# A change to a kernel

A Trainium2 kernel in raw Bass. Each change is traced through the code before it is run; then its result is given, and at the end why.

## The inputs

From the reference program:

~~~python
kernel_name = 'mk_vit_tower_cls_d2_tok_img1024_r4_85823e'
~~~

The reference program's inputs, by name, type and shape:

~~~text
x: float32 [8, 256, 64, 2]
cls_tok: float32 [1, 1, 256]
L0_tok_log_dt: float32 [256]
L0_tok_inv_A_real: float32 [256, 64]
L0_tok_A_imag: float32 [256, 64]
L0_tok_B_ri: float32 [256, 64, 2]
L0_attn_W_qkv: float32 [256, 768]
L0_attn_b_qkv: float32 [768]
L0_attn_W_proj: float32 [256, 256]
L0_attn_b_proj: float32 [256]
L0_ffn_Wr: float32 [256, 8]
L0_ffn_W1: float32 [8, 256, 384]
L0_ffn_W2: float32 [8, 384, 256]
L0_ffn_W3: float32 [8, 256, 384]
L1_attn_in_proj_w: float32 [768, 256]
L1_attn_in_proj_b: float32 [768]
L1_attn_out_proj_w: float32 [256, 256]
L1_attn_out_proj_b: float32 [256]
L1_attn_Qp_w: float32 [64, 256]
L1_attn_Qp_b: float32 [64]
L1_attn_Kp_w: float32 [64, 256]
L1_attn_Kp_b: float32 [64]
L1_attn_Vp_w: float32 [256, 256]
L1_attn_Vp_b: float32 [256]
L1_attn_lam: float32 []
L1_attn_ff1_w: float32 [1024, 256]
L1_attn_ff1_b: float32 [1024]
L1_attn_ff2_w: float32 [256, 1024]
L1_attn_ff2_b: float32 [256]
L1_attn_ln1_g: float32 [256]
L1_attn_ln1_b: float32 [256]
L1_attn_ln2_g: float32 [256]
L1_attn_ln2_b: float32 [256]
L1_ffn_w_gate: float32 [704, 256]
L1_ffn_w_up: float32 [704, 256]
L1_ffn_w_down: float32 [256, 704]
~~~

## The kernel

This version passes the check below. Parts that the changes do not touch are left out, as marked.

~~~python
import math
from contextlib import ExitStack
import concourse.bass as bass
from concourse import mybir
ALU = mybir.AluOpType
ACT = mybir.ActivationFunctionType
AX = mybir.AxisListType
F32 = mybir.dt.float32
I32 = mybir.dt.int32
U32 = mybir.dt.uint32
ds = bass.ds
P = 128
BATCH = 8
HID = 256
SEQ = 256
# ... lines 16 to 18 left out
TILES = BATCH * 2 + 1
# ... lines 20 to 24 left out
        self.base, self.before, self.n = 0, 0, 0
    def begin(self):
        self.before, self.n = self.base + self.n, 0
# ... lines 28 to 37 left out
    def wait(self):
        self.eng.wait_ge(self.sem, self.base + self.n)
# ... lines 40 to 58 left out
def accurate_exp(nc, s, x, n, p):
    ts, stt = nc.vector.tensor_scalar, nc.vector.scalar_tensor_tensor
# ... lines 61 to 66 left out
    s(stt(x, p, -LN2_HIGH, x, ALU.mult, ALU.add))
    s.wait()
    s(stt(x, p, -LN2_LOW, x, ALU.mult, ALU.add))
# ... lines 70 to 73 left out
    for k in range(6, 0, -1):
        s(stt(p, p, 1.0 / math.factorial(k), x, ALU.add, ALU.mult))
        s.wait()
    s(stt(x, p, 1.0, n, ALU.add, ALU.mult))
    s.wait()
def tokenizer(nc, mem, io, loads, sem, sb, pb):
# ... lines 80 to 103 left out
    ps = pb("tk_ps", [P, 8, 512])
# ... lines 105 to 122 left out
    with nc.Block() as block:
# ... lines 124 to 260 left out
        def _(dve):
            s = Steps(dve, vst)
            tt, ts, stt = nc.vector.tensor_tensor, nc.vector.tensor_scalar, nc.vector.scalar_tensor_tensor
# ... lines 264 to 266 left out
            s(stt(zr, decay, -0.5, dt, ALU.mult, ALU.mult))
            s(stt(zi, frequency[:, :], 0.5, dt, ALU.mult, ALU.mult))
# ... lines 269 to 284 left out
            s(stt(Q[:, 1, :, 1], zi, 2.0, rden, ALU.mult, ALU.mult))
            s.wait()
            dve.sem_inc(chain, 1)
            def grow(m, j, lo, n, parts):
                hs = slice(lo, lo + n)
# ... lines 290 to 310 left out
            s(stt(W16[:, 1], Q[:, 0, :, 8], 2.0, W[:, 1], ALU.mult, ALU.mult))
# ... lines 312 to 359 left out
        def _(pe):
            def products(k, p, first):
# ... lines 362 to 369 left out
                for i in range(HB // 2):
                    for r in range(2):
                        for j in range(2):
                            for q in range(2):
                                rows = slice(q * NST, (q + 1) * NST)
                                outs = slice((2 * j + q) * NB, (2 * j + q + 1) * NB)
# ... lines 376 to 387 left out
            for g in range(BATCH):
                for a in range(NA):
                    for j in range(2):
                        half = slice(j * HH, (j + 1) * HH)
# ... lines 392 to 394 left out
def aggregate(nc, mem, tiles=range(TILES)):
    for t in tiles:
        nc.vector.bn_aggr(mem["mv"][:, t, :], mem["bn"][:, t, :])
def reciprocal_deviation(nc, pool, mem, s, ranges=(slice(0, TILES),)):
    mv, rstd, mhalf = mem["mv"], mem["rstd"], mem["mhalf"]
    for r in ranges:
        s(nc.gpsimd.tensor_scalar(rstd[:, r], mv[:, r, 1], LN_EPS, None, ALU.add))
        s(nc.gpsimd.memset(mhalf[:, r], -0.5))
    s.wait()
    for r in ranges:
        s(nc.gpsimd.tensor_tensor(rstd[:, r], rstd[:, r], mhalf[:, r], ALU.pow))
    s.wait()
def shift(nc, pool, mem, s, ranges=(slice(0, TILES),)):
    for r in ranges:
        s(nc.gpsimd.tensor_tensor(mem["nmr"][:, r], mem["mv"][:, r, 0], mem["rstd"][:, r], ALU.mult))
    s.wait()
    for r in ranges:
        s(nc.gpsimd.tensor_scalar(mem["nmr"][:, r], mem["nmr"][:, r], -1.0, None, ALU.mult))
    s.wait()
# ... lines 414 to 420 left out
def normalise(nc, mem, t, out):
    h, mv, rstd = mem["h"], mem["mv"], mem["rstd"]
    if isinstance(t, int):
        src, m, r = h[:, t, :], mv[:, t, 0:1], rstd[:, t:t + 1]
    else:
        src, m, r = h[:, ds(t, 1), :], mv[:, ds(t, 1), 0], rstd[:, ds(t, 1)]
# ... lines 427 to 436 left out
def banded_scores(nc, s, S, T):
    tt, stt = nc.vector.tensor_tensor, nc.vector.scalar_tensor_tensor
    s(stt(T[0], T[0], 0.1, T[1], ALU.add, ALU.add))
# ... lines 440 to 445 left out
def banded_attention(nc, mem, w, d, loads, sem, sb, pb):
# ... lines 447 to 457 left out
    S = sb("ba_s", [P, 2, 2, TOK])
# ... lines 459 to 468 left out
    ROWS = 32
    ptm = sb("ba_ptm", [P, 2, BATCH, ROWS])
# ... lines 471 to 473 left out
    ps = pb("ba_ps", [P, 8, 512])
    XB, QB, KB, VB, CB, YB = 0, 1, 3, 5, 6, 7
    names = ("xn_ready", "x_ps", "xt_ready", "xc_ready", "q_ps", "k_ps", "qk_sb", "v_ps", "v_sb", "s_ps",
# ... lines 477 to 481 left out
    FIRST, REST = (slice(0, 2), slice(CLS, TILES)), (slice(2, CLS),)
    with nc.Block() as block:
# ... lines 484 to 494 left out
        def _(pool):
# ... lines 496 to 498 left out
            reciprocal_deviation(nc, pool, mem, s, FIRST)
# ... lines 500 to 510 left out
            for u in range(2):
                front(u, u)
                with_bias(u, u)
                if u == 0:
                    pool.wait_ge(z["stat_rest"], 1)
                    reciprocal_deviation(nc, pool, mem, s, REST)
# ... lines 517 to 528 left out
            reciprocal_deviation(nc, pool, mem, s, (slice(0, CLS),))
        @block.scalar
        def _(act):
# ... lines 532 to 586 left out
            nc.scalar.activation(ptm[:, :, :, :].rearrange("p c b m -> p c (b m)")[:, :, 0:(ROWS + 1) * (BATCH - 1) + 1:ROWS + 1],
# ... lines 588 to 595 left out
        def _(dve):
            s = Steps(dve, z["vst"], 16)
            tt, ts, stt = nc.vector.tensor_tensor, nc.vector.tensor_scalar, nc.vector.scalar_tensor_tensor
            def measure(tiles, done):
                for t in tiles:
                    s(nc.vector.bn_stats(mem["bn"][:, t, :], h[:, t, :]))
                s.wait()
                for t in tiles:
                    s(nc.vector.bn_aggr(mem["mv"][:, t, :], mem["bn"][:, t, :]))
# ... lines 605 to 614 left out
            def values(u):
                dve.wait_ge(z["v_ps"], u + 1)
                tt(v[:, ds(u, 1), :, :] if not isinstance(u, int) else v[:, u],
                   ps[:, VB, :].rearrange("p (c d) -> p c d", c=2), bc(w["bv"][:, :], 1, 2), ALU.add
                   ).then_inc(z["v_sb"], 1)
            def output(u, p):
# ... lines 621 to 624 left out
                for t in range(2):
                    s(stt(on[:, t, :], vc[:, ds(u, 1), :], E[:, p, t, 0:1], ps[:, VB, t * SEQ:(t + 1) * SEQ],
# ... lines 627 to 632 left out
            def add(u, p):
# ... lines 634 to 639 left out
                for t in range(2):
                    s(nc.vector.bn_stats(mem["bn"][:, ds(2 * u + t, 1), :], h[:, ds(2 * u + t, 1), :]))
                s.wait()
            BAND, FINISH = 8, 8
            def body(u, p, first, more):
# ... lines 645 to 654 left out
                if more:
                    values(u + 1)
# ... lines 657 to 661 left out
            nc.vector.tensor_reduce(sel[:, :], ident[:, :].rearrange("p (g m) -> p m g", m=ROWS)[:, 0:BATCH, :], AX.X, ALU.add
# ... lines 663 to 668 left out
            values(0)
# ... lines 670 to 691 left out
            aggregate(nc, mem, range(CLS - 1))
            nc.vector.bn_aggr(mem["mv"][:, CLS - 1, :], mem["bn"][:, CLS - 1, :]).then_inc(z["mv_ready"], 1)
# ... lines 694 to 696 left out
            s(nc.vector.bn_stats(mem["bn"][:, CLS, :], h[:, CLS, :]))
            s.wait()
            aggregate(nc, mem, (CLS,))
        @block.tensor
        def _(pe):
# ... lines 702 to 725 left out
            def values(u, p):
                for t in range(2):
                    for k in range(KC):
                        last = nc.tensor.matmul(ps[:, VB, t * SEQ:(t + 1) * SEQ], xT[:, p, k, 1 + t * P:1 + (t + 1) * P],
                                                w["qkv"][:, k, 2 * SEQ:3 * SEQ],
                                                start=(k == 0), stop=(k == KC - 1))
                last.then_inc(z["v_ps"], 1)
# ... lines 733 to 800 left out
            def body(u, p, first, more):
# ... lines 802 to 814 left out
                values(u + 1, 1 - p)
# ... lines 816 to 823 left out
            values(0, 0)
# ... lines 825 to 833 left out
            for b in range(BATCH):
                for c in range(2):
                    g = ROWS * ((2 * b + c) % 4)
                    last = nc.tensor.matmul(ps[g:g + ROWS, VB, 0:SEQ], ptm[:, c, b, :], v[:, b, c, :],
# ... lines 838 to 868 left out
def routed_experts(nc, mem, w, d, loads, sem, sb, pb):
# ... lines 870 to 882 left out
    before = sb("ex_before", [P, P])
# ... lines 884 to 922 left out
    ps = pb("ex_ps", [P, 8, 512])
# ... lines 924 to 928 left out
    names = ("norm_ready", "pst", "vst", "fetched", "xn_ready", "x_ps", "xs_ready", "lg_ps", "const_ready", "d_ready",
# ... lines 930 to 936 left out
    with nc.Block() as block:
# ... lines 938 to 965 left out
        def _(pool):
# ... lines 967 to 983 left out
            reciprocal_deviation(nc, pool, mem, s, (slice(CLS, TILES),))
            pool.sem_inc(z["norm_ready"], 1)
# ... lines 986 to 1029 left out
        def _(dve):
            tt, ts, stt = nc.vector.tensor_tensor, nc.vector.tensor_scalar, nc.vector.scalar_tensor_tensor
# ... lines 1032 to 1034 left out
            def rows_normalised(u):
                if u == BATCH:
                    dve.wait_ge(z["norm_ready"], 1)
# ... lines 1038 to 1095 left out
            FIRST, REST = slice(0, FULL), slice(FULL, NT)
# ... lines 1097 to 1136 left out
            def other_rows():
                s(nc.vector.tensor_reduce(begin[:, REST], behind[:, REST, :], AX.X, ALU.add))
                s.wait()
                s(stt(begin[:, REST], nth[:, 0:NT - FULL], off[:, 1, 0:1], begin[:, REST], ALU.add, ALU.add))
# ... lines 1141 to 1148 left out
            def packing():
                s(stt(delta[:, :], cum[:, 0:NE], float(P), base[:, :], ALU.mult, ALU.subtract))
                s(stt(jump[:, :], ahead[:, :], -float(FULL), cum[:, 0:NE], ALU.add, ALU.add))
                s(stt(limit[:, :], used[:, :], float(P), base[:, :], ALU.mult, ALU.add))
# ... lines 1153 to 1336 left out
def fused_attention(nc, mem, w, d, loads, sem, sb, pb):
    ident, zt, h = mem["ident"], mem["z"], mem["h"]
    pos_i, share, y_rows = mem["pos_i"], mem["share"], d["y_rows"]
    NH, DH, R, KEEP, FILL = 16, 16, 64, 51, 5
# ... lines 1341 to 1344 left out
    LONG = 16 * TOK
# ... lines 1346 to 1348 left out
    ROWS = 4 * DH
# ... lines 1350 to 1360 left out
    ks = sb("fa_ks", [P, 2, LONG + 1], F32R)
# ... lines 1362 to 1400 left out
    sg = sb("fa_sg", [P, 2])
    sbo = sb("fa_sbo", [P, SEQ])
    dm = sb("fa_dm", [P, KC, NH])
    got = sb("fa_got", [P, 2, 2, SEQ])
    late = got[0:BATCH].rearrange("p t a n -> p (t a n)")
    E2c, WKc, s2c = late[:, 0:W5], late[:, W5:2 * W5], late[:, 2 * W5:2 * W5 + TOK]
    at = sb("fa_at", [P, 2, 2], U32)
    bs, av, dev = sb("fa_bs", [P, 2, 6]), sb("fa_av", [P, 2, 2]), sb("fa_dev", [P, 2, 2])
    v2all = qs[:, 0, 0:BATCH * 2 * SEQ].bitcast(F32).rearrange(
        "p (b c n) -> p b c n", b=BATCH, c=2)
    ps = pb("fa_ps", [P, 8, 512])
    SB, ST, CB, FB = 0, 4, 6, 7
    names = ("norm_ready", "pst", "vst", "vtop", "vfin", "ast", "sig_ready", "w_ready", "wo_ready", "sbo_ps", "sbo_ready", "const_ready",
             "xnc_ready", "xct_ps", "xct_sb", "vc_ps", "vc_ready", "vc_out", "vc_in", "v2c_in", "xn_ready", "zb_ready", "x_ps", "x_taken",
             "q_ps", "q_taken", "k_ps", "k_taken", "qh_ready", "kh_ready", "ql_ready", "kl_ready", "blk_ready", "vblk_ready",
             "q_out", "k_out", "q_in", "k_in", "q2_ps", "q2_taken", "v_ps", "va_taken", "v2_taken", "v2_out", "cq_ps", "mc_ready",
             "pc_ready", "s2row_ready", "s2row_out", "s_ps", "max_done", "nmh_ready", "nms_ready", "mt_ps", "mt_taken", "m_in", "pt_ps",
             "pt_taken", "s2_ps", "m2_ready", "e2_ready", "wk_done", "wk_ready", "wt_ps", "wt_taken", "wc_ps", "wc_taken", "ck_ps",
# ... lines 1419 to 1425 stand in the diff
    TURNED_AT = {0: (0,), 1: (1,), 2: (2, 3), 3: (4,), 4: (5,), 5: (6,), 6: (7, 8), 7: (9,), 8: (10,), 9: (11,), 10: (12,),
                 11: (13,), 12: (14,), 13: (15,)}
    HEADS_AT = {10: (0, 1), 11: (2, 3), 12: (4, 5), 13: (6, 7), 14: (8, 9), 15: (10, 11), 16: (12, 13), 17: (14, 15)}
    MAXES_AT = {11: (0, 1), 12: (2, 3), 13: (4, 5), 14: (6, 7), 15: (8, 9), 16: (10, 11), 17: (12, 13, 14, 15)}
    def bank(j):
        return SB + 2 * (j % 2)
    def staged(eng, body):
        for u in range(BATCH):
            body(u, u % 2, u == 0, u + 1 < BATCH, u + 2 < BATCH, u + 3 < BATCH)
    def slots(strips):
        return strips[:, :, 0:LONG].rearrange("r p (h n) -> r p h n", h=NH)
    def head(j, lo, n):
        return slice(j * TOK + lo, j * TOK + lo + n)
    def group(g):
        return slice(8 * g, 8 * g + 8)
    with nc.Block() as block:
        @block.sync
        def _(sp):
# ... lines 1444 to 1464 left out
            def strips_in(u, p, part, out, read):
# ... lines 1466 to 1475 left out
                else:
                    for i in range(4):
                        sp.dma_start(ks[DH * i:DH * (i + 1), p, 0:LONG].bitcast(F32), src[i // 2]).then_inc(z[read], 16)
            def first_strips_in(part, half):
                cols = slice(half * LONG // 2, (half + 1) * LONG // 2)
                src = d["fa_qk"][part, 0][:, :, NH // 2 * half:NH // 2 * (half + 1), :].rearrange("a d h n -> a d (h n)")
                done = z["half_in"] if half == 0 else z[("q_in", "k_in")[part]]
# ... lines 1483 to 1486 left out
                else:
                    for i in range(4):
                        sp.dma_start(ks[DH * i:DH * (i + 1), 0, cols].bitcast(F32), src[i // 2]).then_inc(done, 16)
# ... lines 1490 to 1498 left out
            def values_out(u, p):
                sp.wait_ge(z["v2_taken"], 2 * u + 2)
# ... lines 1501 to 1524 left out
            def all_class_scores():
                sp.wait_ge(z["s2row_out"], 16 * BATCH)
                sp.wait_ge(z["mixed"], BATCH + 1)
# ... lines 1528 to 1569 left out
            sp.wait_ge(z["vc_out"], 16)
            class_values(0, 0)
            sparse_class_values(0, 0)
            class_scores(0)
            max_rows(0, 0, 0)
            values_out(0, 0)
            for u in range(BATCH):
                body(u, u % 2, u + 1 < BATCH)
            sp.wait_ge(z["fetched"], 16 * len(loads))
        @block.gpsimd
        def _(pool):
            s = Steps(pool, z["pst"])
            g = nc.gpsimd
            def step(ins):
                s(ins)
                s.wait()
# ... lines 1586 to 1600 stand in the diff
                if not isinstance(u, int) or u:
                    pool.wait_ge(z["xn_ready"], u)
                pool.sem_inc(z["pool_go"], 1)
                ps_(g.tensor_scalar(dev[:, 0], av[:, :, 1], LN_EPS, None, ALU.add))
                ps_.wait()
                ps_(g.tensor_tensor(dev[:, 0], dev[:, 0], mem["mhalf"][:, 0:2], ALU.pow))
                ps_.wait()
                ps_(g.tensor_tensor(dev[:, 1], av[:, :, 0], dev[:, 0], ALU.mult))
                ps_.wait()
                pool.sem_inc(z["pool_go"], 1)
# ... lines 1611 to 1619 stand in the diff
            step(g.memset(dm[:, :, :], 1.0))
            step(g.affine_select(out=dm[:, :, :], in_=dm[:, :, :], compare_op=ALU.is_ge, fill=0.0, base=0,
                                 pattern=[[128, KC], [-16, NH]], channel_multiplier=1))
            step(g.affine_select(out=dm[:, :, :], in_=dm[:, :, :], compare_op=ALU.is_ge, fill=0.0, base=15,
                                 pattern=[[-128, KC], [16, NH]], channel_multiplier=-1))
            pool.wait_ge(z["mixed"], 1)
            step(g.memset(mem["mhalf"][:, 0:2], -0.5))
            reciprocal_deviation(nc, pool, mem, s, (slice(CLS, TILES),))
            shift(nc, pool, mem, s, (slice(CLS, TILES),))
            pool.sem_inc(z["normc_ready"], 1)
            deviations(0)
            routed_rows(1)
            def base(u):
                pool.wait_ge(z["xn_ready"], u + 1)
                g.tensor_tensor(zt[:, ds(2 * u, 2), :], xn[:, :, :], bc(sbo[:, :], 1, 2), ALU.add
                                ).then_inc(z["zb_ready"], 1)
# ... lines 1636 to 1671 left out
            def body(u, p, first, more, two, three):
# ... lines 1673 to 1684 left out
                if three:
                    routed_rows(u + 3)
# ... lines 1687 to 1692 left out
            step(g.tensor_scalar(w["o"][:, :, :], w["o"][:, :, :], sg[:, 0:1], None, ALU.mult))
            pool.sem_inc(z["wo_ready"], 1)
            clear_spent(pool, mem)
            pool.wait_ge(z["sbo_ready"], 1)
            base(0)
            pool.wait_ge(z["xnc_ready"], 1)
            step(g.memset(zt[:, CLS, :], 0.0))
            step(g.tensor_tensor(zt[0:BATCH, CLS, :], xnc[0:BATCH, :], sbo[0:BATCH, :], ALU.add))
            step(g.memset(vblk[:, :, :, :], 0.0))
            step(g.tensor_copy(vblk[0:NH, 0, :, DH], ident[0:NH, 0:NH]))
            step(g.tensor_copy(vblk[0:NH, 1, :, DH], ident[0:NH, 0:NH]))
            deviations(1)
            low_maxima(0, 0)
            routed_rows(2)
            low_maxima(0, 1)
# ... lines 1708 to 1713 stand in the diff
            cp(sg[:, 1:2], w["lam"][:, :], ACT.Exp, scale=-1.0).then_inc(z["ast"], 1)
            act.wait_ge(z["const_ready"], 1)
            for p in range(2):
                cp(qs[ROWS:P, p, :], v2c[ROWS:P, 0, 0:1].broadcast_to([P - ROWS, LONG]), ACT.Copy
                   ).then_inc(z["qrows_ready"], 1)
            act.wait_ge(z["normc_ready"], 1)
            normalised(nc, mem, h, CLS, xnc[:, :]).then_inc(z["xnc_ready"], 1)
            def rows(u):
                if not isinstance(u, int) or u:
                    act.wait_ge(z["zb_ready"], u)
                    act.wait_ge(z["x_ps"], u)
                act.wait_ge(z["norm_ready"], u + 1)
                for t in range(2):
                    last = cp(xn[:, t, :], h[:, ds(2 * u + t, 1), :].rearrange("p o n -> p (o n)"), ACT.Identity, bias=dev[:, 1, t:t + 1],
                              scale=dev[:, 0, t:t + 1])
# ... lines 1729 to 1741 left out
                       ).then_inc(z["q_taken"], 1)
            def keys(u):
                if not isinstance(u, int) or u:
                    act.wait_ge(z["kl_ready"], u)
                    act.wait_ge(z["blk_ready"], 2 * u)
                for c in range(KC):
                    act.wait_ge(z["k_ps"], KC * u + c + 1)
                    cp(kf[:, c, :], ps[:, SB + 2 + c, 0:TOK], ACT.Identity, bias=w["bqk"][:, KC + c:KC + c + 1]
                       ).then_inc(z["k_taken"], 1)
            def sparse_operands(u):
                act.wait_ge(z["q2_ps"], 2 * u + 1)
                cp(q2[0:R, :], ps[0:R, SB, 0:TOK], ACT.Identity, bias=w["bq2"][:, 0:1], scale=0.125
                   ).then_inc(z["q2_taken"], 1)
                act.wait_ge(z["q2_ps"], 2 * u + 2)
                cp(k2[0:R, :], ps[0:R, SB + 1, 0:TOK], ACT.Identity, bias=w["bq2"][:, 1:2]).then_inc(z["q2_taken"], 1)
# ... lines 1757 to 1763 stand in the diff
                act.wait_ge(z["mc_ready"], u + 1)
                if not isinstance(u, int) or u:
                    act.wait_ge(z["pt_ps"], u)
                cp(pc[:, :], ps[0:NH, SB, 0:TOK], ACT.Exp, bias=nmc[:, 0:1]).then_inc(z["pc_ready"], 1)
                if not isinstance(u, int) or u:
                    act.wait_ge(z["s2row_out"], 16 * u)
                cp(s2row[:, :], ps[0:1, SB + 1, 0:TOK], ACT.Copy).then_inc(z["s2row_ready"], 1)
                act.wait_ge(z["pc_ready"], u + 1)
                if not isinstance(u, int) or u >= 2:
                    act.wait_ge(z["quad_ps"], QUADS * (u - 1))
                cp(e0T[0:NH, p, SEQ:TOK], pc[:, 0:1], ACT.Copy).then_inc(z["e0_ready"], 1)
            def turned_class_probs(u, p):
                act.wait_ge(z["pt_ps"], u + 1)
                cp(pcT[:, p, :, :], ps[:, FB, 0:2 * NH].rearrange("p (c h) -> p c h", c=2), ACT.Copy
                   ).then_inc(z["pt_taken"], 1)
# ... lines 1779 to 1786 left out
            def probs(u, j):
# ... lines 1788 to 1790 left out
                cp(eT[:, j % 8, :], ps[:, ST + j % 2, :], ACT.Exp).then_inc(z["e_ready"], 1)
# ... lines 1792 to 1797 left out
            def sparse_probs(u):
# ... lines 1799 to 1801 left out
                for t in range(2):
                    last = cp(E2[:, t, 0:TOK], ps[:, ST + t, 0:TOK], ACT.Exp, bias=nm2[:, t:t + 1],
# ... lines 1804 to 1817 left out
            def body(u, p, first, more, two, three):
# ... lines 1819 to 1840 left out
                if more:
                    values(u + 1, 1 - p, 0)
# ... lines 1843 to 1847 left out
                if more:
                    values(u + 1, 1 - p, 1)
# ... lines 1850 to 1875 left out
            values(0, 0, 0)
            values(0, 0, 1)
# ... lines 1878 to 1886 left out
        def _(dve):
            tt, ts, stt = nc.vector.tensor_tensor, nc.vector.tensor_scalar, nc.vector.scalar_tensor_tensor
# ... lines 1889 to 1900 left out
            s(ts(sg[:, 0:1], sg[:, 1:2], 1.0, None, ALU.add))
            s.wait()
            s(nc.vector.reciprocal(sg[:, 0:1], sg[:, 0:1]))
            s.wait()
            s(ts(sg[:, 1:2], sg[:, 0:1], -1.0, 1.0, ALU.mult, ALU.add))
            s.wait()
            dve.sem_inc(z["sig_ready"], 1)
            def mix_class():
                rows = slice(0, BATCH)
                dve.wait_ge(z["got_c"], 32)
                for a in range(2):
                    s(stt(h[rows, CLS, :], xn[rows, a, :], share[rows, a, CLS:TILES], h[rows, CLS, :], ALU.mult, ALU.add))
                    s.wait()
                s(nc.vector.bn_stats(mem["bn"][:, CLS, :], h[:, CLS, :]))
                s.wait()
                nc.vector.bn_aggr(mem["mv"][:, CLS, :], mem["bn"][:, CLS, :]).then_inc(z["mixed"], 1)
            def mix(u, part):
                if part == 0:
                    mx.unit(u)
                    dve.wait_ge(z["got_in"], 64 * (u + 1))
                elif part == 2:
                    if not isinstance(u, int) or u:
                        dve.wait_ge(z["norm_ready"], u)
# ... lines 1924 to 1927 left out
                    return
                mx.wait()
                if part == 3:
                    dve.sem_inc(z["dve_go"], 1)
                    for t in range(2):
                        last = nc.vector.bn_aggr(av[:, t, :], bs[:, t, :])
                    last.then_inc(z["mixed"], 1)
                    mx.end()
                    return
                for t in range(2):
                    tile = ds(2 * u + t, 1)
                    mx(stt(h[:, tile, :], got[:, t, part, :].unsqueeze(1), share[:, part, tile], h[:, tile, :], ALU.mult,
                           ALU.add))
            def mix_all(u):
                for part in range(4):
# ... lines 1943 to 1951 stand in the diff
            s.wait()
            dve.sem_inc(z["const_ready"], 1)
            TOP_STEPS = 2 * (2 * ROUNDS + 1) + 2 * 5
            st = Steps(dve, z["vtop"], TOP_STEPS)
            def high_queries(u, p):
                if not isinstance(u, int) or u:
                    dve.wait_ge(z["q_out"], 64 * u)
                dve.wait_ge(z["q_taken"], KC * (u + 1))
                high_part(nc.vector, qhl[:, 0], qf[:, p]).then_inc(z["qh_ready"], 1)
            def high_keys(u):
                if not isinstance(u, int) or u:
                    dve.wait_ge(z["k_out"], 64 * u)
                dve.wait_ge(z["k_taken"], KC * (u + 1))
                high_part(nc.vector, khl[:, 0], kf[:, :, :]).then_inc(z["kh_ready"], 1)
            def values(u, p, t):
# ... lines 1967 to 1973 stand in the diff
                    dve.wait_ge(z["pc_ready"], u)
                dve.wait_ge(z["cq_ps"], u + 1)
                nc.vector.tensor_reduce(nmc[:, :], ps[0:NH, SB, 0:TOK], AX.X, ALU.max, negate=True
                                        ).then_inc(z["mc_ready"], 1)
            def head_max(u, j):
                if j == 0 and (not isinstance(u, int) or u):
                    dve.wait_ge(z["ck_ps"], u)
                    dve.wait_ge(z["nms_ready"], 2 * u)
                dve.wait_ge(z["s_ps"], N * u + j + 1)
                b = bank(j)
                nc.vector.tensor_reduce(nm[:, :, j], ps[:, b:b + 2, 0:TOK], AX.X, ALU.max, negate=True
                                        ).then_inc(z["max_done"], 1)
            def high_maxima(u, k):
                if not isinstance(u, int) or u:
                    dve.wait_ge(z["mt_ps"], 2 * u + k - 1)
                dve.wait_ge(z["max_done"], N * u + 8 * k + 8)
                high_part(nc.vector, nms[:, :, k, 0], nm[:, :, group(k)]).then_inc(z["nmh_ready"], 1)
            def sparse_max(u):
# ... lines 1992 to 1994 left out
                nc.vector.tensor_reduce(nm2[:, :], ps[:, ST:ST + 2, 0:TOK], AX.X, ALU.max, negate=True
# ... lines 1996 to 2008 left out
            def kept_weights(s, src, dst, total, keptv, rv, om):
                s(stt(dst, dst, -1.5, src, ALU.is_lt, ALU.mult))
# ... lines 2011 to 2013 left out
                s(stt(keptv, total, 1e-9, keptv, ALU.mult, ALU.add))
# ... lines 2015 to 2025 left out
            def keep_weights(u, t):
                kept_weights(st, E2[:, t, 0:TOK], WK[:, t, 0:TOK], sums2[:, t:t + 1], kept[:, t:t + 1], r2[:, t:t + 1],
                             sg[:, 1:2])
# ... lines 2029 to 2039 left out
            def statistics(u):
                dve.wait_ge(z["z_added"], u + 1)
                for t in range(2):
                    nc.vector.bn_stats(mem["bn"][:, ds(2 * u + t, 1), :], zt[:, ds(2 * u + t, 1), :]
# ... lines 2044 to 2050 left out
            def class_row_weights():
                dve.wait_ge(z["e2c_ready"], 1)
                B8 = slice(0, BATCH)
                for r in range(ROUNDS):
                    keep_round(s, r, E2c[:, :], WKc[:, :], top[B8, :], rep[B8, :])
                kept_weights(s, E2c[:, 0:TOK], WKc[:, 0:TOK], sums2c[:, 0:1], kept[B8, 0:1], r2c[:, 0:1], sg[B8, 1:2])
# ... lines 2057 to 2065 left out
            def body(u, p, first, more, two, three):
                st.unit(u)
                rounds = iter([(t, r) for t in range(2) for r in range(ROUNDS)])
                for sl in range(SLOTS):
# ... lines 2070 to 2072 left out
                        high_queries(u + 1, 1 - p)
                    if sl == 1 and two:
                        mix(u + 2, 1)
                    if sl == 1 and more:
                        high_keys(u + 1)
                    if sl in (5, 6) and two:
                        mix(u + 2, sl - 3)
                    if sl == 6 and not first:
                        add_attention(u - 1)
                    if sl == 7 and not first:
                        statistics(u - 1)
                    if sl == 8 and more:
                        class_max(u + 1)
                    elif sl == 8:
                        class_row_max()
                    if sl == 8 and more:
# ... lines 2089 to 2097 stand in the diff
                                sparse_max(u + 1)
                    for _ in range(ROUNDS_AT.get(sl, 0)):
                        t, r = next(rounds)
                        keep(u, t, r)
                        if r == ROUNDS - 1:
                            keep_weights(u, t)
                if not more:
                    class_row_weights()
                shares(u)
                st.end()
# ... lines 2108 to 2117 stand in the diff
               ).then_inc(z["vc_ready"], 1)
# ... lines 2119 to 2124 stand in the diff
                    high_maxima(0, j // 8)
                if j == 9:
                    sparse_max(0)
# ... lines 2128 to 2133 stand in the diff
            s(tt(zt[0:BATCH, CLS, :], zt[0:BATCH, CLS, :], ps[0:BATCH, SB + 2, 0:SEQ], ALU.add))
            s.wait()
            s(nc.vector.bn_stats(mem["bn"][:, CLS, :], zt[:, CLS, :]))
            s.wait()
            dve.wait_ge(z["vfin"], 2 * BATCH)
            aggregate(nc, mem, range(2 * BATCH - 2, TILES))
        @block.tensor
        def _(pe):
            mm = nc.tensor.matmul
            def turn_rows(u):
                pe.wait_ge(z["xn_ready"], u + 1)
                if not isinstance(u, int) or u:
                    pe.wait_ge(z["mt_taken"], 2 * u - 1)
                for k in range(KC):
                    for t in range(2):
                        last = nc.tensor.transpose(ps[:, FB, k * 2 * P + t * P:k * 2 * P + (t + 1) * P],
# ... lines 2150 to 2168 left out
            def values(u, t):
                if t == 0 and isinstance(u, int) and u == 0:
                    pe.wait_ge(z["x_taken"], 1)
                elif t == 0 and isinstance(u, int) and u == 1:
                    pe.wait_ge(z["e0_ready"], 2)
                elif t == 0:
                    pe.wait_ge(z["z_added"], u - 1)
                else:
                    pe.wait_ge(z["va_taken"], 2 * u + 1)
                    pe.wait_ge(z["v2_taken"], 2 * u + 1)
                for k in range(KC):
                    last = mm(ps[:, FB, :], xT[:, k, 1 + t * P:1 + (t + 1) * P], w["v"][:, k, :], start=(k == 0),
                              stop=(k == KC - 1))
                last.then_inc(z["v_ps"], 1)
            def class_query(u):
                pe.wait_ge(z["q2_taken"], 2 * u + 2)
                pe.wait_ge(z["blk_ready"], 2 * u + 2)
                for c in range(KC):
                    mm(ps[0:NH, SB, 0:TOK], qblk[:, c, :], kf[:, c, :], start=(c == 0), stop=(c == KC - 1))
                mm(ps[0:1, SB + 1, 0:TOK], q2[0:R, 0:1], k2[0:R, :], start=True, stop=True).then_inc(z["cq_ps"], 1)
            def head_scores(u, p, j):
                by_halves = isinstance(u, int) and u == 0
                if by_halves and j == 0:
                    pe.wait_ge(z["half_in"], 96)
# ... lines 2193 to 2195 left out
                if j == 0:
                    pe.wait_ge(z["k_taken"], KC * (u + 1))
                    if isinstance(u, int) and u == 0:
                        pe.wait_ge(z["const_ready"], 2)
                        pe.wait_ge(z["qrows_ready"], 2)
# ... lines 2201 to 2205 left out
                for t in range(2):
                    last = mm(ps[:, b + t, 0:WID], qs[0:TOPS, p, head(j, 1 + t * P, P)], ks[0:TOPS, p, head(j, 0, WID)],
                              start=True, stop=True)
                last.then_inc(z["s_ps"], 1)
            def sparse_scores(u):
                if isinstance(u, int) and u == 0:
                    pe.wait_ge(z["sbo_ready"], 1)
# ... lines 2213 to 2215 left out
                for t in range(2):
                    last = mm(ps[:, ST + t, 0:TOK], q2[:, 1 + t * P:1 + (t + 1) * P], k2[:, :], start=True, stop=True)
                last.then_inc(z["s2_ps"], 1)
            def turn_class_probs(u):
                pe.wait_ge(z["pc_ready"], u + 1)
                pe.wait_ge(z["va_taken"], 2 * u + 2)
                pe.wait_ge(z["v2_taken"], 2 * u + 2)
# ... lines 2223 to 2249 left out
            def turned_scores(u, p, j):
# ... lines 2251 to 2258 left out
                for c in range(2):
                    last = mm(ps[:, ST + j % 2, c * SEQ:(c + 1) * SEQ], ks[:, p, head(j, 1 + c * P, P)],
# ... lines 2261 to 2297 left out
            def project(u, p, done=False):
# ... lines 2299 to 2303 left out
                pe.wait_ge(z["v2_taken"], 2 * u + 2)
                pe.wait_ge(z["v2c_in"], 16 * (u + 1))
                for t in range(2):
                    dst, cols = ps[:, FB, t * SEQ:(t + 1) * SEQ], slice(t * P, (t + 1) * P)
# ... lines 2308 to 2327 left out
            def body(u, p, first, more, two, three):
                for sl in range(SLOTS):
# ... lines 2330 to 2344 left out
                    if sl == 8 and more:
                        class_query(u + 1)
                    if sl in (8, 10) and more:
                        values(u + 1, (sl - 8) // 2)
# ... lines 2349 to 2359 left out
                        for j in HEADS_AT.get(sl, ()):
                            head_scores(u + 1, 1 - p, j)
                            if j == 9:
                                sparse_scores(u + 1)
                    if sl == 17 and two:
                        turn_rows(u + 2)
            pe.wait_ge(z["xnc_ready"], 1)
            for k in range(KC):
                last = nc.tensor.transpose(ps[:, CB, k * BATCH:(k + 1) * BATCH], xnc[0:BATCH, k * P:(k + 1) * P],
                                           ident[0:BATCH, 0:BATCH])
            last.then_inc(z["xct_ps"], 1)
            turn_rows(0)
            projected(0, 0, "q_ps")
            projected(0, 1, "k_ps")
            sparse_operands(0)
# ... lines 2375 to 2388 stand in the diff
                if j == 9:
                    sparse_scores(0)
                    turn_maxima(0, 0, True)
            turn_rows(1)
            staged(pe, body)
            project(BATCH - 1, 1, True)
            pe.wait_ge(z["cc_ready"], BATCH)
            for c in range(QUADS):
                last = mm(ps[0:BATCH, SB + 2, 0:SEQ], ccT[:, c, :], w["o"][:, c, :], start=False, stop=(c == QUADS - 1))
            last.then_inc(z["yc_ps"], 1)
def feed_forward(nc, mem, w, weights, own, loads, sem, sb, pb):
    h, zt, ident, mv, bn = mem["h"], mem["z"], mem["ident"], mem["mv"], mem["bn"]
    FF = 1024
    NF = FF // P
    x = sb("ff_x", [P, 2, SEQ])
    xT = sb("ff_xT", [P, 2, KC, P])
# ... lines 2405 to 2415 left out
    ps = pb("ff_ps", [P, 8, 512])
    XB, HB, YB = 0, 2, 6
    names = ("norm_ready", "xn_ready", "x_ps", "xt_ready", "xb_ready", "hid_ps", "hid_ready", "y_ps", "ag_ready",
# ... lines 2419 to 2425 left out
        return min(max(u - 1, 0), PARTS) if isinstance(u, int) else u - 1
    def part(u):
        return raw[:, (u - 1) * NB:u * NB, :] if isinstance(u, int) else raw[:, ds((u - 1) * NB, NB), :]
    with nc.Block() as block:
        @block.sync
        def _(sp):
            sp.dma_start(*own[-1]).then_inc(z["columns_in"], 16)
            for name, (dst, src) in zip(("f1_in", "f2_in"), weights):
                sp.dma_start(dst, src).then_inc(z[name], 16)
            for dst, src in own[:-1]:
                sp.dma_start(dst, src).then_inc(z["own_in"], 16)
            for dst, src in loads:
                sp.dma_start(dst, src).then_inc(z["fetched"], 16)
            if loads:
                sp.wait_ge(z["fetched"], 16 * len(loads))
# ... lines 2441 to 2450 stand in the diff
            s.wait()
            def with_bias(u, p):
                pool.wait_ge(z["xn_ready"], u + 1)
                if not isinstance(u, int) or u >= 2:
                    pool.wait_ge(z["y_read"], u - 1)
                s(nc.gpsimd.tensor_tensor(xb[:, p, :], x[:, p, :], w["g1"][:, :], ALU.mult))
                s.wait()
                nc.gpsimd.tensor_tensor(xb[:, p, :], xb[:, p, :], w["c2"][:, :], ALU.add).then_inc(z["xb_ready"], 1)
            def held(u, p):
                if not isinstance(u, int) or u >= 2:
                    pool.wait_ge(z["h_done"], u - 1)
                nc.gpsimd.tensor_tensor(hb[:, p, :], tile_of(h, u), w["b2"][:, :], ALU.add
                                        ).then_inc(z["hb_ready"], 1)
            def body(u, p):
                s.base, s.n = s.before + 3 * u + ROUNDED * parts_before(u), 0
                if not isinstance(u, int) or u + 1 < TILES:
# ... lines 2467 to 2492 left out
        def _(act):
# ... lines 2494 to 2498 left out
            def turned(u, p):
                act.wait_ge(z["x_ps"], u + 1)
                for k in range(KC):
                    last = nc.scalar.activation(xT[:, p, k, :], ps[:, XB + p, k * P:(k + 1) * P], ACT.Identity,
                                                bias=w["gb1"][:, 1, k:k + 1], scale=w["gb1"][:, 0, k:k + 1])
                last.then_inc(z["xt_ready"], 1)
            def hidden(u, p):
                act.wait_ge(z["hid_ps"], u + 1)
                for f in range(NF):
                    nc.scalar.activation(hid[:, p, f, :], ps[:, HB + 2 * p + f // 4, (f % 4) * P:(f % 4 + 1) * P],
                                         ACT.Relu, bias=w["c1"][:, f:f + 1]).then_inc(z["hid_ready"], 1)
            def body(u, p, first, more):
                if not isinstance(u, int) or u + 2 < TILES:
                    centred(u + 2, p)
                if more:
# ... lines 2514 to 2523 stand in the diff
            hidden(0, 0)
            pipelined(act, TILES, body)
        @block.vector
        def _(dve):
            s = Steps(dve, z["vst"])
            tt, stt = nc.vector.tensor_tensor, nc.vector.scalar_tensor_tensor
            def finish(u, p):
                dve.wait_ge(z["dev_ready"], u + 1)
                dve.wait_ge(z["hb_ready"], u + 1)
                y = ps[:, YB + p, 0:SEQ]
                s(stt(y, y, ag[:, p, 0:1], w["g2"][:, :], ALU.subtract, ALU.mult))
                s.wait()
                s(stt(tile_of(h, u), y, dev[:, p:p + 1], hb[:, p, :], ALU.mult, ALU.add))
                s.wait()
                dve.sem_inc(z["h_done"], 1)
                s(nc.vector.bn_stats(tile_of(bn, u), tile_of(h, u)))
            def sums(u, p):
# ... lines 2541 to 2549 left out
                s(nc.vector.bn_aggr(ag[:, p, :], st[:, p, :]))
# ... lines 2551 to 2572 left out
            aggregate(nc, mem)
# ... lines 2574 to 2639 left out
def quantised_ffn(nc, mem, w, out, sem, sb, pb):
# ... lines 2641 to 2661 left out
    ps = pb("qf_ps", [P, 8, 512])
# ... lines 2663 to 2667 left out
    names = ("norm_ready", "xn_ready", "vst", "pst", "wt_ps", "wt_act", "wt_dve", "xg_ready", "xq_ready", "x_ps",
# ... lines 2669 to 2698 left out
    with nc.Block() as block:
# ... lines 2700 to 2709 left out
        def _(pool):
            s = Steps(pool, z["pst"])
            for some in (slice(0, 2), slice(2, TILES)):
                reciprocal_deviation(nc, pool, mem, s, (some,))
                shift(nc, pool, mem, s, (some,))
                pool.sem_inc(z["norm_ready"], 1)
# ... lines 2716 to 2736 left out
        def _(act):
# ... lines 2738 to 2742 left out
            act.wait_ge(z["norm_ready"], 1)
            centred(0, 0)
            centred(1, 1)
            act.wait_ge(z["norm_ready"], 2)
# ... lines 2747 to 2783 left out
        def _(dve):
# ... lines 2785 to 2824 left out
            def both_grids(u, p):
                xs, xts, xms = blocks(x[:, p, :]), blocks(xt[:, p, :]), blocks(xm[:, p, :])
                hs, hts, hms = blocks(hid[:, :]), blocks(ht[:, p, :]), blocks(hm[:, p, :])
                stt = nc.vector.scalar_tensor_tensor
# ... lines 2829 to 2845 left out
                x_shares = s(stt(xts, xs, 1.0 - 2.0 ** -24, bc(xiv, 2, BLK), ALU.mult, ALU.mult))
# ... lines 2847 to 2853 left out
                h_shares = s(stt(hts, hs, 1.0 - 2.0 ** -24, bc(hiv, 2, BLK), ALU.mult, ALU.mult))
# ... lines 2855 to 2957 left out
def vision_tower(nc, d, out):
    with ExitStack() as top:
# ... lines 2960 to 2975 left out
        mem = {"h": keep("h", [P, TILES, SEQ]), "ident": keep("ident", [P, P]),
               "mv": keep("mv", [P, TILES, 2]), "bn": keep("bn", [P, TILES, 6]),
# ... lines 2978 to 2980 left out
        wf = {"qk": keep("wf_qk", [P, KC, 2 * SEQ]), "qk2": keep("wf_qk2", [P, KC, P]),
# ... lines 2982 to 2984 left out
              "bo": keep("wf_bo", [P, SEQ]), "lam": keep("wf_lam", [P, 1])}
        load_f = [(wf["qk"][:, :, :], d["qk"].rearrange("(k p) n -> p k n", p=P)),
# ... lines 2987 to 2992 left out
                  (wf["bo"][:, :], d["L1_attn_out_proj_b"].partition_broadcast(P)),
# ... lines 2994 to 3041 left out
def layouts(inputs):
    import numpy as np
    a = {k: np.asarray(v) for k, v in inputs.items()}
    mixed = np.arange(P).reshape(2, 8, 8).transpose(1, 0, 2).reshape(P)
    def by_state(v):
        return np.ascontiguousarray(v.reshape(2, P, NST)[:, mixed].transpose(0, 2, 1).reshape(P, P))
# ... lines 3048 to 3059 left out
    d = {"qk": turned(in_w[:2 * SEQ]), "b_in": turned(in_b[:2 * SEQ].reshape(2 * KC, P)),
# ... lines 3061 to 3069 left out
         "x": np.ascontiguousarray(a["x"].reshape(BATCH, 2, P, NST, 2)[:, :, mixed].transpose(4, 1, 3, 0, 2)
                                   .reshape(2, P, BATCH, P)),
         "L0_tok_B_ri": np.stack([by_state(a["L0_tok_B_ri"][:, :, r]) for r in range(2)]),
         "L0_tok_log_dt": np.ascontiguousarray(a["L0_tok_log_dt"].reshape(2, P)[:, mixed].reshape(-1)),
# ... lines 3074 to 3099 left out
~~~

## The check

Each version is built for the chip and then run in the instruction-level simulator with its race detector on. The run must end, and the outputs must be finite and agree with the reference within bounds. A version can fail by a data race, a semaphore race, a deadlock, NaN or inf, wrong values, a read of memory that it has not written, or a refusal by the build. The simulator fills memory that was never written with NaN and refuses most reads of bytes that still belong to an earlier tile. The race detector takes semaphore waits and drains, with what follows from them, as order. Queue order serves between TensorE's matmuls and transposes, except in the row-tile case below; on another engine it does not order a compute instruction's write after an earlier compute instruction's read, whatever the distance. It also counts as data races, when nothing orders them, two engines on one PSUM bank and 32-partition quadrant, reads included; two matmuls from different row tiles of one tiling mode into one bank and quadrant; and two Pool instructions in which different Q7 cores both read or both write the same 16 partitions, the cores being counted from each operand's start partition. A wait on an engine's compute instruction covers its earlier compute instructions. Most reads of SBUF or PSUM bytes last written under another tensor's name are refused, padding included.

## Change 1, to the kernel above

~~~diff
--- before.py
+++ after.py
@@ -1419,7 +1419,7 @@
              "e0_ready", "st_ps", "e_ready", "quad_ps", "cx_taken", "sm_out", "sm_in", "rs_ready", "rs_out",
              "rsb_in", "cn_ready", "cc_ready", "proj_ps", "z_added", "fetched", "s2c_in", "m2c_ready", "e2c_ready", "wkc_ready",
              "wct_ps", "wcm_ready", "v2_in", "yc_ps", "dve_go", "pool_go", "pe_go",
-             "at_ready", "qrows_ready", "half_in", "got_c", "got_in", "vcomb", "mixed", "pnorm", "normc_ready")
+             "at_ready", "early_stats", "qrows_ready", "half_in", "got_c", "got_in", "vcomb", "mixed", "pnorm", "normc_ready")
     z = {n: sem("fa_" + n, n in ("got_c", "got_in")) for n in names}
     ROUNDS_AT = {0: 2, 2: 2, 3: 2, 4: 2, 5: 2, 6: 1, 7: 2, 8: 1}
     SLOTS = 18
@@ -1586,15 +1586,19 @@
             def gather(out, index, done):
                 g.indirect_dma_start(out=out, out_offset=None, in_=y_rows[:, :],
                                      in_offset=bass.IndirectOffsetOnAxis(ap=index, axis=0)).then_inc(z[done], 16)
-            def routed_rows(u):
+            def routed_index(u):
                 if not isinstance(u, int) or u:
                     pool.wait_ge(z["mixed"], u + 1)
                 g.tensor_copy(at[:, :, :], pos_i[:, :, ds(2 * u, 2)]).then_inc(z["at_ready"], 1)
+            def routed_gathers(u):
                 pool.wait_ge(z["at_ready"], u + 1)
                 pool.sem_inc(z["pool_go"], 1)
                 for t in range(2):
                     for a in range(2):
                         gather(got[:, t, a, :], at[:, a, t:t + 1], "got_in")
+            def routed_rows(u):
+                routed_index(u)
+                routed_gathers(u)
             def deviations(u):
                 ps_.unit(u)
                 pool.wait_ge(z["mixed"], u + 2)
@@ -1611,9 +1615,10 @@
                 g.tensor_scalar(dev[:, 1], dev[:, 1], -1.0, None, ALU.mult).then_inc(z["norm_ready"], 1)
                 ps_.end()
             ps_ = Steps(pool, z["pnorm"], 3)
+            routed_index(0)
             for a in range(2):
                 gather(xn[0:BATCH, a, :], pos_i[0:BATCH, a, CLS:TILES], "got_c")
-            routed_rows(0)
+            routed_gathers(0)
             step(g.tensor_scalar(w["bqk"][:, 0:KC], w["bqk"][:, 0:KC], 0.25, None, ALU.mult))
             step(g.tensor_scalar(w["bq2"][:, 0:1], w["bq2"][:, 0:1], 0.125, None, ALU.mult))
             pool.sem_inc(z["w_ready"], 1)
@@ -1708,6 +1713,9 @@
             class_values(0, 0)
             staged(pool, body)
             shared_context(BATCH - 1, 1)
+            pool.wait_ge(z["early_stats"], 1)
+            reciprocal_deviation(nc, pool, mem, s, (slice(0, 2 * BATCH - 2),))
+            shift(nc, pool, mem, s, (slice(0, 2 * BATCH - 2),))
         @block.scalar
         def _(act):
             cp = nc.scalar.activation
@@ -1757,7 +1765,7 @@
             def values(u, p, t):
                 if t == 0 and (not isinstance(u, int) or u >= 2):
                     act.wait_ge(z["quad_ps"], QUADS * (u - 1))
-                act.wait_ge(z["v_ps"], 2 * u + t + 1)
+                act.wait_ge(z["v2_taken"], 2 * u + t + 1)
                 cp(v[:, p, t, :, 0:DH], ps[:, FB, 0:SEQ].rearrange("p (h d) -> p h d", h=NH), ACT.Copy
                    ).then_inc(z["va_taken"], 1)
             def class_probs(u, p):
@@ -1943,9 +1951,10 @@
                     mix(u, part)
             mx = Steps(dve, z["vcomb"], 6)
             mix_class()
+            s(nc.vector.memset(ks[ROWS:P, 0, :].bitcast(F32), 1.0))
             mix_all(0)
             s(nc.vector.memset(v[:, :, :, :, DH:STRIP], 0.0))
-            s(nc.vector.memset(ks[ROWS:P, :, :].bitcast(F32), 1.0))
+            s(nc.vector.memset(ks[ROWS:P, 1, :].bitcast(F32), 1.0))
             s.wait()
             s(nc.vector.memset(v[:, :, :, :, DH:DH + 1], 1.0))
             s(nc.vector.memset(ks[0:ROWS, :, LONG:LONG + 1].bitcast(F32), 0.0))
@@ -1967,7 +1976,7 @@
                 if t == 0 and (not isinstance(u, int) or u >= 2):
                     dve.wait_ge(z["proj_ps"], u - 1)
                     dve.wait_ge(z["v2_out"], 16 * (u - 1))
-                dve.wait_ge(z["va_taken"], 2 * u + t + 1)
+                dve.wait_ge(z["v_ps"], 2 * u + t + 1)
                 tt(v2[:, p, t, :], ps[:, FB, SEQ:2 * SEQ], w["bv2"][:, :], ALU.add).then_inc(z["v2_taken"], 1)
             def class_max(u):
                 if not isinstance(u, int) or u:
@@ -2089,9 +2098,9 @@
                         values(u + 1, 1 - p, 0)
                     if more:
                         for j in MAXES_AT.get(sl, ()):
+                            if j == 0:
+                                values(u + 1, 1 - p, 1)
                             head_max(u + 1, j)
-                            if j == 1:
-                                values(u + 1, 1 - p, 1)
                             if j % 8 == 7:
                                 high_maxima(u + 1, j // 8)
                             if j == 9:
@@ -2108,10 +2117,6 @@
             high_queries(0, 0)
             high_keys(0)
             mix_all(1)
-            dve.wait_ge(z["sbo_ps"], 1)
-            s(stt(sbo[:, :], w["bo"][:, :], sg[:, 0:1], ps[:, ST + 1, 0:SEQ], ALU.mult, ALU.add))
-            s.wait()
-            dve.sem_inc(z["sbo_ready"], 1)
             dve.wait_ge(z["vc_ps"], 1)
             nc.vector.tensor_copy(vc8[:, 0:SEQ], ps[0:BATCH, ST, 0:SEQ]).then_inc(z["vc_ready"], 1)
             tt(vc8[:, SEQ:2 * SEQ], ps[0:BATCH, ST, SEQ:2 * SEQ], w["bv2"][0:BATCH, :], ALU.add
@@ -2119,6 +2124,10 @@
             values(0, 0, 0)
             values(0, 0, 1)
             class_max(0)
+            dve.wait_ge(z["sbo_ps"], 1)
+            s(stt(sbo[:, :], w["bo"][:, :], sg[:, 0:1], ps[:, ST + 1, 0:SEQ], ALU.mult, ALU.add))
+            s.wait()
+            dve.sem_inc(z["sbo_ready"], 1)
             for j in range(N):
                 head_max(0, j)
                 if j % 8 == 7:
@@ -2128,6 +2137,7 @@
             staged(dve, body)
             dve.wait_ge(z["vfin"], 2 * BATCH - 2)
             aggregate(nc, mem, range(2 * BATCH - 2))
+            dve.sem_inc(z["early_stats"], 1)
             add_attention(BATCH - 1)
             statistics(BATCH - 1)
             dve.wait_ge(z["yc_ps"], 1)
@@ -2375,14 +2385,14 @@
             for k in range(KC):
                 last = mm(ps[0:BATCH, ST, :], xTc[:, k, :], w["v"][:, k, :], start=(k == 0), stop=(k == KC - 1))
             last.then_inc(z["vc_ps"], 1)
+            values(0, 0)
+            values(0, 1)
+            class_query(0)
             pe.wait_ge(z["wo_ready"], 1)
             for c in range(QUADS):
                 last = mm(ps[:, ST + 1, 0:SEQ], w["bvs"][:, c:c + 1].broadcast_to([P, P]), w["o"][:, c, :], start=(c == 0),
                           stop=(c == QUADS - 1))
             last.then_inc(z["sbo_ps"], 1)
-            values(0, 0)
-            values(0, 1)
-            class_query(0)
             turn_class_probs(0)
             for j in range(N):
                 head_scores(0, 0, j)
@@ -2441,10 +2451,9 @@
         @block.gpsimd
         def _(pool):
             s = Steps(pool, z["pst"])
-            for some in (slice(0, 2), slice(2, TILES)):
-                reciprocal_deviation(nc, pool, mem, s, (some,))
-                shift(nc, pool, mem, s, (some,))
-                pool.sem_inc(z["norm_ready"], 1)
+            reciprocal_deviation(nc, pool, mem, s, (slice(2 * BATCH - 2, TILES),))
+            shift(nc, pool, mem, s, (slice(2 * BATCH - 2, TILES),))
+            pool.sem_inc(z["norm_ready"], 1)
             clear_spent(pool, mem)
             pool.wait_ge(z["own_in"], 16 * len(own) - 16)
             s(nc.gpsimd.tensor_tensor(w["c2"][:, :], w["c2"][:, :], w["b1"][:, :], ALU.add))
@@ -2514,10 +2523,9 @@
                     hidden(u + 1, 1 - p)
                 if not isinstance(u, int) or u + 2 < TILES:
                     turned(u + 2, p)
-            act.wait_ge(z["norm_ready"], 1)
             centred(0, 0)
             centred(1, 1)
-            act.wait_ge(z["norm_ready"], 2)
+            act.wait_ge(z["norm_ready"], 1)
             act.wait_ge(z["columns_in"], 16)
             turned(0, 0)
             turned(1, 1)
~~~

### Trace

1. Hunks in order.
   - `names` gains `early_stats`.
   - Pool's `routed_rows` splits into `routed_index` (`at`, `at_ready`) and `routed_gathers` (`got`, `pool_go`). Index 0 moves ahead of the class gathers into `xn`.
   - The Pool tail waits on `early_stats`, then writes `rstd`, `mhalf`, `nmr` for tiles 0..13 from `mv`.
   - ACT `values` waits on `v2_taken`, and DVE `values` on `v_ps` (bank FB = 7).
   - The `ks` memset is split by p.
   - `values(u+1,1-p,1)` runs before `head_max(u+1,0)`.
   - The DVE `sbo` step moves behind `class_max(0)`.
   - DVE increments `early_stats` after `aggregate(range(14))`.
   - PE issues `values(0,*)` and `class_query(0)` before the `sbo` matmuls (bank ST+1 = 5).
   - Feed-forward computes deviations only for tiles 14..16, and its `norm_ready` now ends at 1.

2. Index split. For u = 0 `routed_index` waits on nothing and copies `pos_i` into `at` with `at_ready` += 1. The class gathers read `pos_i` and do not touch `at`. `routed_gathers(0)` then does `pool.wait_ge(z["at_ready"], 1)` before any gather reads `at`. For u = 1..7 `routed_rows` calls both parts in the old order, with `mixed` ≥ u+1 still in front of the rewrite of `at`. The order holds.

3. Bank FB handover. Does anything now let ACT and DVE read bank 7 together? PE `values(0,0)` ends with `v_ps` = 1. DVE waits for 1, reads columns 256..511 and raises `v2_taken` to 1. ACT waits for 1, reads columns 0..255 and raises `va_taken` to 1. PE `values(0,1)` waits for both at 1. For t = 1 all three counts are 2, and in unit 7 they reach 16. `turn_class_probs` waits for `va_taken` and `v2_taken` at 2u+2, so a reader that finishes last is still covered before FB is reused there. `project` names `v2_taken`, and ACT's later read is covered by the earlier `va_taken` wait on the same PE queue. The chain is serial, with the two readers swapped.

4. Overwriting `v2` and `v`. DVE keeps `proj_ps` and `v2_out` in front of its t = 0 write, and ACT keeps `quad_ps`. Those guards did not depend on which engine read first.

5. Could the earlier `values(u+1,1-p,1)` block DVE? It sits at slot 11, before `head_max(u+1,0)`. PE issues `values(u+1,1)` at slot 10 and `head_scores` j = 0 also at slot 10. That `values` call needs only `va_taken` and `v2_taken` at 2(u+1)+1, from the t = 0 halves; DVE issues its half at slot 8. The ACT call order around it is partly left out, but its new wait is met by DVE slot 8, which needs only `v_ps`. No cycle is visible.

6. Prologue order. PE now needs `blk_ready` ≥ 2 in `class_query(0)` before it reaches the `sbo` matmuls, while Pool blocks at `pool.wait_ge(z["sbo_ready"], 1)`. Would Pool supply `blk_ready` only after that wait? The Pool lines from `step(g.tensor_scalar(w["o"]...` down to `staged(pool, body)` are printed, and none of them builds the block for u = 0. So that increment comes from the left-out lines before `wo_ready` or from another engine. `q2_taken` comes from ACT. DVE `class_max(0)` needs `cq_ps`, which precedes the `sbo` matmuls, and only then does DVE wait for `sbo_ps`. PE's `turn_class_probs(0)` needs `pc_ready` from ACT, which does not wait on `sbo` in any printed line. No deadlock shows.

7. Bank ST+1 in the prologue. The `sbo` matmuls write bank 5, and DVE reads it after `sbo_ps`. `sparse_scores(0)` waits for `sbo_ready` before reusing ST+1. The moved read is still fenced.

8. `ks` memset. Rows 64..127 with p = 0 are written before `mix_all(0)`, and p = 1 after it. The following `s.wait()` counts both, and `const_ready` follows. The strip loads touch rows 0..63 only. An extra step on `s` is absorbed because `wait` uses its running `n`. This closes.

9. Feed-forward. `centred(0,0)` and `centred(1,1)` read `rstd` and `nmr` of tiles 0 and 1, written by Pool in the previous Block. Both helper functions end with `s.wait()`. Tiles 14..16 lie behind the single `norm_ready`, which is waited on before the later `centred` calls in `body`. `mhalf[:, 0:14]` is rewritten on Pool after the waits inside `deviations`. Names and ranges are covered.

10. The new cross-engine read. DVE does:
   `aggregate(nc, mem, range(2 * BATCH - 2))`
   `dve.sem_inc(z["early_stats"], 1)`
   `aggregate` issues 14 bare `nc.vector.bn_aggr(mem["mv"][:, t, :], ...)`, with neither `s(...)` nor `then_inc`. Pool does `pool.wait_ge(z["early_stats"], 1)` and at once reads `mv[:, 0:14, 1]` in `reciprocal_deviation`, then `mv[:, 0:14, 0]` in `shift`. Which instruction carries the completion of the 14 writes?

11. `dve.sem_inc` stands alone, not attached to a `bn_aggr`. The Trainium skill's PSUM page separates engine instructions from sequencer-only ones such as nops and semaphore operations. It says the sequencer waits only for earlier instructions to be dispatched, so a trailing increment can fire while the producer is in flight; the increment belongs on the producer or on a drain. Could an earlier wait cover it? `dve.wait_ge(z["vfin"], 14)` precedes the aggregates and covers only the `bn_stats`. The code's own usage agrees: `sbo_ready`, `const_ready` and `sig_ready` each follow an `s.wait()`, and in `mix` the ending `bn_aggr` carries `last.then_inc(z["mixed"], 1)`. The earlier attention likewise attaches `then_inc(z["mv_ready"], 1)` to the last `bn_aggr` of tiles 0 to 15.

12. Trip by trip: the 14 `bn_aggr` enter DVE's queue, up to eight deep, so the last several can be pending when the sequencer executes the increment. Pool then passes its wait and reads `mv` for tiles such as 12 and 13, which DVE has not finished writing. The rule that a wait on an engine's instruction covers earlier ones does not help, because the awaited increment belongs to no datapath instruction.

13. Weighing. The swapped FB readers and the moved `sbo` step close by their semaphores. The uncovered access is `mv[:, 0:14]`, written by DVE and read by Pool, with only a dispatch-time increment between them. That is a data race in SBUF whatever values result; stale values would be secondary. The remaining doubt is whether the detector treats a bare `sem_inc` as covering the engine's earlier work. The forecast is a data race on `mv`.

Verdict before the run: it fails with a data race (chance of passing: 15 in 100).

### Result

The version failed with a data race.

~~~text
RaceCondition: Single-core race (core 0)
READ(mv) without proper synchronization with prior op WRITE(mv) which is DVE instruction #1249, but this READ is only synchronized with DVE instructions through #1248.
Prior Instruction I-10515 : DVE BNStatsAggregate wait:S[fa_vfin]>=14 out=[dt.float32@mv_set:[[34, 128], [1, 2]]] in=[dt.float32@bn_set:[[102, 128], [1, 6]]] 
Current Instruction I-7951 :  PL TensorScalarPtr wait:S[fa_early_stats]>=1 out=[dt.float32@rstd_set:[[17, 128], [1, 14]]] in=[dt.float32@mv_set+1:[[34, 128], [2, 14]], 0.00001] op0=AluOpType.add reverse0=False op1=AluOpType.bypass reverse1=False apply_transpose=False is_tensor_scalar_addr=False is_scalar_tensor_tensor=False is_tensor_tensor_scan=False negate_second_output=False  update:S[fa_pst]++1
~~~

## Trying a fix

Steps 10 to 12 found it. DVE #1249 (`fa_vfin` >= 14) is the first of 14 bare `bn_aggr`; with the standalone `early_stats` increment, Pool's `mv` read is synchronized only through #1248, so it is unordered. The repair must attach the increment to the last `bn_aggr`, as `mv_ready` does.

~~~diff
--- before.py
+++ after.py
@@ -2137,6 +2137,6 @@
             staged(dve, body)
             dve.wait_ge(z["vfin"], 2 * BATCH - 2)
-            aggregate(nc, mem, range(2 * BATCH - 2))
-            dve.sem_inc(z["early_stats"], 1)
+            aggregate(nc, mem, range(2 * BATCH - 3))
+            nc.vector.bn_aggr(mem["mv"][:, 2 * BATCH - 3, :], mem["bn"][:, 2 * BATCH - 3, :]).then_inc(z["early_stats"], 1)
             add_attention(BATCH - 1)
             statistics(BATCH - 1)
~~~

Tiles 0 to 12 stay in `aggregate`, and tile 13's `bn_aggr` raises `early_stats` to 1 on completion, which covers the earlier thirteen before either Pool helper reads `mv`. The count and the semaphore stay the same, and the later aggregates write only tiles 14 to 16. The remaining risk is a second fault in the feed-forward hunks, whose `norm_ready` and `clear_spent` rest partly on left-out lines; the printed ranges and counts agree, so a pass is likely. Chance of passing: 88 in 100.

The patched version passed the check.

The run confirms that tying `early_stats` to tile 13's `bn_aggr` cures the race in this check; the patched version was not run on a chip. It gives up neither Pool's early deviations nor the other hunks, none of which a run tested alone. The forecast's "the later aggregates write only tiles 14 to 16" holds in this Block; the feed-forward's `aggregate(nc, mem)` writes all 17. The try's "must attach" is too strict: a wait on the completion of the last `bn_aggr` before the `sem_inc`, or an increment on a drain, would order the read as well. No other printed place needs the mend.

## Why change 1 failed

The deciding rule is on the Trainium skill's PSUM page: a semaphore operation runs on the sequencer, which waits only for dispatch, so the increment belongs on the producer or on a drain. The same aggregates stand in the kernel before the change, but there Pool computed these deviations only in the later feed-forward Block. By that rule a chip could also let Pool read stale `mv` (not run).

The trace in hindsight. The forecast was right, by the real cause. Steps 10 and 11 decided it. One clause of step 5 is false: it says DVE slot 8 "needs only `v_ps`", but DVE `values` for t = 0 also waits on `proj_ps` and `v2_out` from unit 2 on, as step 4 itself says, and slot 8 supplies only the t = 0 half of ACT's new waits, the t = 1 half coming at slot 11. The verdict does not rest on that clause. Step 6 is the weak one: it says none of the printed Pool lines builds the block for u = 0, but they call helpers whose bodies are left out, so the source of `blk_ready` was a guess. Step 5 likewise leaves part of ACT's order open. The patched version passes with the reordered prologue and the swapped bank FB readers unchanged, which settles both doubts for the check. The result also settles step 13's doubt: the detector does not count a bare `sem_inc` as covering earlier DVE instructions whose completion nothing has waited for.

To carry over. When a change adds a cross-engine reader released by a standalone `sem_inc`, check that the completion of the last producing instruction, or of a later compute instruction on its engine, is waited on first or that engine drained, or that the increment is attached to one of these instructions or to a drain after the producer.
